# A change to a kernel

A Trainium2 kernel in raw Bass. Each change is traced through the code before it is run; then its result is given, and at the end why.

## The inputs

From the reference program:

~~~python
kernel_name = 'mk_adaln_attn_ffn_d1_seqx_r8_0e911f'
~~~

The reference program's inputs, by name, type and shape:

~~~text
x: float32 [32, 32, 128]
itok_B_0_15: int32 [32]
itok_B_0_2: int32 [32]
L0_cond_weights: float32 [16, 128, 128]
L0_cond_b: float32 [16, 128]
L0_attn_time_decay: float32 [128]
L0_attn_time_first: float32 [128]
L0_attn_time_mix_key: float32 [1, 1, 128]
L0_attn_time_mix_value: float32 [1, 1, 128]
L0_attn_time_mix_receptance: float32 [1, 1, 128]
L0_attn_w_key: float32 [128, 128]
L0_attn_w_value: float32 [128, 128]
L0_attn_w_receptance: float32 [128, 128]
L0_attn_w_output: float32 [128, 128]
L0_attn_rms_key: float32 [128]
L0_attn_rms_value: float32 [128]
L0_attn_rms_receptance: float32 [128]
L0_attn_rms_output: float32 [128]
L0_cond2_W1: float32 [128, 32]
L0_cond2_b1: float32 [32]
L0_cond2_v: float32 [32]
L0_ffn_shared_gate: float32 [128, 352]
L0_ffn_shared_up: float32 [128, 352]
L0_ffn_shared_down: float32 [352, 128]
L0_ffn_routed_gate: float32 [7, 128, 352]
L0_ffn_routed_up: float32 [7, 128, 352]
L0_ffn_routed_down: float32 [7, 352, 128]
L0_ffn_Wr: float32 [128, 7]
L0_ffn_routing_bias: float32 [7]
~~~

## The kernel

This version passes the check below. Parts that the changes do not touch are left out, as marked.

~~~python
from contextlib import ExitStack
import concourse.bass as bass
from concourse import mybir
ALU = mybir.AluOpType
ACT = mybir.ActivationFunctionType
AX_X = mybir.AxisListType.X
F32 = mybir.dt.float32
F32R = mybir.dt.float32r
BF16 = mybir.dt.bfloat16
I32 = mybir.dt.int32
P = 128
B, T, D = 32, 32, 128
SUBJECTS = 16
GATHER = {"vector": (0, 7), "scalar": (7, 14), "gpsimd": (14, 16)}
TILES = B * T // P
HALVES = 2
HB = B // HALVES
HT = TILES // HALVES
N = HB * T
TP = T + 1
HID = 352
CH = [(0, 128), (128, 128), (256, HID - 256)]
NCH = len(CH)
E_ROUTED = 7
E_ALL = E_ROUTED + 1
A_DIM = 32
GU = 2 * HID
PACK = GU + NCH * D
ROUND = 12582912.0
RMS_EPS = 1e-8
TINY = 1e-5
WIDE = 128
BIG = 1e30
COL = {n: i for i, n in enumerate(
    ["decay", "first", "mix_k", "mix_v", "mix_r", "rms_k", "rms_v", "rms_r", "rms_o"])}
def adaln_attention_ffn(nc, x, x_t, subject, prompt_type, cond, cols, attn_w, w1, b1_v,
                        router_w, router_b, experts, out):
    ctx = ExitStack()
    with ctx:
        def sb(name, shape, dt=F32):
            return ctx.enter_context(nc.sbuf_tensor(name, shape, dt))
        def sem(name):
            return ctx.enter_context(nc.semaphore(name))
# ... lines 44 to 48 left out
        vec = sb("vec", [P, len(COL)])
        aw = sb("aw", [P, 4, D])
# ... lines 51 to 57 left out
        ident = sb("ident", [P, P])
        ones = sb("ones", [P, P])
# ... lines 60 to 77 left out
        abs_sum = sb("abs_sum", [P, 4])
        w_mean = sb("w_mean", [P, 4])
        w_scale = sb("w_scale", [P, 4])
        w_back = sb("w_back", [P, 4])
        w_round = sb("w_round", [P, 4, D])
        w_clip = sb("w_clip", [P, 4, D])
        w_q = sb("w_q", [P, 4, D], BF16)
        h_pad = sb("h_pad", [P, HALVES, HB, TP])
        shifted = sb("shifted", [P, HALVES, 3, N])
        mixed = sb("mixed", [P, HALVES, 3, N])
        square = sb("square", [P, HALVES, 3, N])
        weighted = sb("weighted", [P, HALVES, 3, N])
# ... lines 90 to 107 left out
        x2 = sb("x2", [P, TILES, D])
# ... lines 109 to 130 left out
        acc_sb = square[:, :, 0, :]
        final = weighted[:].rearrange("p h m n -> p (h m n)")[:, 0:TILES * D].rearrange(
            "p (n d) -> p n d", n=TILES)
        ps = [ctx.enter_context(nc.psum_tensor(f"ps{i}", [P, 512], F32)) for i in range(8)]
        gate_ps, up_ps, bc_ps, acc_ps = ps[0:2], ps[2:4], ps[4:6], ps[6:8]
        def tiles(ap):
            return ap.rearrange("p (n c) -> p n c", n=HT)
        def steps(ap):
            return ap.rearrange("p (b t) -> p b t", t=T)
        def lane(ap, n):
            return ap.broadcast_to([P, n])
        names = """in_subj in_vec in_aw in_small in_x in_type in_cond stored
            const_ready zeros_ready zero_ready ident_ready one_less_done decay_done log_w_ready scan_ready abs_ready
            tot_ready w_mean_ready w_q_ready back_ready penalty_ready count_ready ptype_ready
            h_ps h_ready shift_ready mix_ready square_ready weighted_ready weighted_r weighted_t sumsq_ready
            meansq_ready rms_ready scale_ready scale_bc quant_ready proj_ready back_bc back_sb
            k_ready eps_ready val_ready newv_ready e2v_ready r_ready exp_r_ready dec_arg_ready new_arg_ready dec_ready new_ready
            old_arg_ready new_u_arg_ready e1_ready e2_ready lead_ready alpha_ready old_v_ready numerator_ready o_ready sq_o wo_ready wo_t sumsq_o meansq_o rms_o scale_o
            bc_o quant_o out_ps x2_ready x2_t_ps x2_t_ready w1_ps tanh_ready score_ps
            soft_arg exp_s blocks_ready pooled_ps y_ready y_hi_ready y_split logit_ps
            exp_l route_ready vec_step pool_step pool_in
            weight_split column_ready expert_used bc_ready yw_ready yw_hi_ready yw_split gu_ready silu_ready
            hid_ready hid_hi_ready hid_split acc_ready acc_out out_t out_ready""".split()
        s = {n: sem(n) for n in names}
        gathered = {k: sem("gathered_" + k) for k in GATHER}
        table = "a subject's number is a row of the table of subjects"
        def gather(name, engine, eng, copy):
            first, end = GATHER[name]
            eng.wait_ge(s["in_subj"], 16)
# ... lines 160 to 173 left out
        def _(sp):
            sp.dma_start(subj[:], subject).then_inc(s["in_subj"], 16)
            sp.dma_start(cond_all[:].rearrange("p s d -> p (s d)"), cond).then_inc(s["in_cond"], 16)
            x_half = x_ch[:].rearrange("p (h b) t -> p h (b t)", h=HALVES)
            sp.dma_start(x_half[:, 0, :], x_t[:, 0:N]).then_inc(in_xt[0], 16)
            sp.dma_start(aw[:].rearrange("p m d -> p (m d)"), attn_w).then_inc(s["in_aw"], 16)
            sp.dma_start(x_half[:, 1, :], x_t[:, N:]).then_inc(in_xt[1], 16)
            for g in range(4):
                sp.dma_start(ptype_i[32 * g:32 * g + 32, :],
                             prompt_type[g:g + 1, :].broadcast_to([32, TILES])
                             ).then_inc(s["in_type"], 16)
            sp.dma_start(x_tok[:], x.rearrange("b t d -> (b t) d").rearrange("(n p) d -> p n d", p=P)
                         ).then_inc(s["in_x"], 16)
            sp.dma_start(w1_sb[:], w1).then_inc(s["in_small"], 16)
            sp.dma_start(b1v[:], b1_v).then_inc(s["in_small"], 16)
            sp.dma_start(wr[:, 0:E_ROUTED], router_w).then_inc(s["in_small"], 16)
            sp.dma_start(rbias[:], router_b.broadcast_to([P, E_ROUTED])).then_inc(s["in_small"], 16)
            for k, (first, end) in GATHER.items():
                sp.wait_ge(gathered[k], HALVES * (end - first))
            for e in range(2):
                sp.dma_start(raw[:, e, :], experts[e]).then_inc(expert_in[e], 16)
            with sp.Fori(0, E_ALL // 2 - 1) as i:
                for b in range(2):
                    sp.wait_ge(s["weight_split"], i * 2 + (b + 1))
                    sp.dma_start(raw[:, b, :], experts[bass.ds(i * 2 + (b + 2), 1)].rearrange(
                        "e p n -> p (e n)")).then_inc(expert_in[b], 16)
            sp.wait_ge(s["out_ready"], 1)
            o_v = out.rearrange("b t d -> (b t) d").rearrange("(n p) d -> p n d", p=P)
            sp.dma_start(o_v[:, 0:HT, :], final[:, 0:HT, :]).then_inc(s["stored"], 16)
            sp.wait_ge(s["out_ready"], 2)
            sp.dma_start(o_v[:, HT:, :], final[:, HT:, :]).then_inc(s["stored"], 16)
            sp.wait_ge(s["stored"], 32)
        @block.gpsimd
        def _(pool):
            step = [0]
            def then(ins):
                step[0] += 1
                ins.then_inc(s["pool_step"], 1)
                pool.wait_ge(s["pool_step"], step[0])
            pool.memset(zeros[:], 0.0).then_inc(s["zeros_ready"], 1)
            pool.memset(ident[:], 0.0).then_inc(s["zero_ready"], 1)
            pool.wait_ge(s["zero_ready"], 1)
            pool.affine_select(out=ident[:], in_=ident[:], compare_op=ALU.not_equal, fill=1.0, base=0,
                               pattern=[[-1, P]], channel_multiplier=1).then_inc(s["ident_ready"], 1)
            pool.memset(ones[:], 1.0).then_inc(s["const_ready"], 1)
            pool.memset(zero_col[:], 0.0).then_inc(s["const_ready"], 1)
            pool.memset(wr[:, E_ROUTED:], 0.0).then_inc(s["const_ready"], 1)
            pool.memset(neg_half[:], -0.5).then_inc(s["const_ready"], 1)
            pool.memset(h_pad[:, :, :, 0:1], 0.0).then_inc(s["const_ready"], 1)
            pool.memset(k_pad[:, :, :, 0:1], 0.0).then_inc(s["const_ready"], 1)
            pool.memset(dec_pad[:, :, :, 0:1], 0.0).then_inc(s["const_ready"], 1)
            pool.memset(new_pad[:, :, :, 0:1], 0.0).then_inc(s["const_ready"], 1)
            pool.memset(newv_pad[:, :, :, 0:1], 0.0).then_inc(s["const_ready"], 1)
            pool.memset(blocks[:], 0.0).then_inc(s["const_ready"], 1)
            pool.wait_ge(s["const_ready"], 10)
            for g in range(4):
                then(pool.iota(diff[32 * g:32 * g + 32, :], pattern=[[1, T]], base=0,
# ... lines 231 to 245 left out
            def term(dst, kind, rows):
                then(pool.tensor_tensor(dst[:], is_kind[:, kind, :].unsqueeze(2).broadcast_to(shape),
                                        rows[:].unsqueeze(1).broadcast_to(shape), ALU.mult))
            term(mask, 0, below)
            term(mask_b, 1, above)
            then(pool.tensor_tensor(mask[:], mask[:], mask_b[:], ALU.add))
            term(mask_b, 2, other)
            then(pool.tensor_tensor(mask[:], mask[:], mask_b[:], ALU.add))
            pool.tensor_scalar(penalty[:], mask[:], BIG, -BIG, ALU.mult, ALU.add
                               ).then_inc(s["penalty_ready"], 1)
            for half in range(HALVES):
                pool.wait_ge(s["mix_ready"], 3 * half + 3)
                pool.tensor_tensor(weighted[:, half, 2, :], mixed[:, half, 2, :],
                                   vec[:, 7:8].broadcast_to([P, N]), ALU.mult
                                   ).then_inc(s["weighted_r"], 1)
            for half in range(HALVES):
                pool.wait_ge(s["meansq_ready"], half + 1)
                pool.tensor_tensor(stat[:, half, 1, :], stat[:, half, 0, :], neg_half[:], ALU.pow
                                   ).then_inc(s["rms_ready"], 1)
            def minus(dst, a, b, done):
                pool.tensor_tensor(dst, a, b, ALU.subtract).then_inc(s[done], 1)
            def wkv_args(half):
                old, new = eps[:, half, :, 0:T], eps[:, half, :, 1:TP]
                pool.wait_ge(s["eps_ready"], half + 1)
                minus(steps(dec_arg[:, half, :]), old, new, "dec_arg_ready")
                minus(steps(new_arg[:, half, :]), k_pad[:, half, :, 1:TP], new, "new_arg_ready")
                pool.wait_ge(s["new_u_arg_ready"], half + 1)
                minus(arg[:, half, 0, :], arg[:, half, 1, :], lead[:, half, :], "old_arg_ready")
            def values(half):
                pool.wait_ge(s["new_ready"], half + 1)
                pool.wait_ge(s["val_ready"], half + 1)
                pool.tensor_tensor(newv_pad[:, half, :, 1:TP], new_pad[:, half, :, 1:TP],
                                   steps(val[:, half, :]), ALU.mult).then_inc(s["newv_ready"], 1)
                pool.wait_ge(s["e2_ready"], half + 1)
                pool.tensor_tensor(prod[:, half, 2, :], e12[:, half, 1, :], val[:, half, :], ALU.mult
                                   ).then_inc(s["e2v_ready"], 1)
# ... lines 282 to 300 left out
            def split(e, pair, b):
                w = raw[:, b, :]
                pool.wait_ge(expert_in[b], (pair + 1) * 16)
                pool.tensor_tensor(w_hi[b][:], w, zero_col[:].broadcast_to([P, PACK]), ALU.add).then_inc(s["pool_in"], 1)
                pool.wait_ge(s["pool_in"], e + 1)
                pool.tensor_tensor(w_lo[b][:], w, w_hi[b][:].bitcast(F32), ALU.subtract
                                   ).then_inc(s["weight_split"], 1)
# ... lines 308 to 314 left out
        def _(act):
# ... lines 316 to 320 left out
            def per_half(f):
                for half in range(HALVES):
                    f(half)
            def shift(half):
                act.wait_ge(s["h_ready"], half + 1)
                act.wait_ge(s["one_less_done"], 1)
                for m in range(3):
                    act.activation(steps(shifted[:, half, m, :]), h_pad[:, half, :, 0:T], ACT.Identity,
                                   scale=one_less[:, m:m + 1]).then_inc(s["shift_ready"], 1)
            def squares(half):
                for m in range(3):
                    act.wait_ge(s["mix_ready"], 3 * half + m + 1)
                    act.activation(square[:, half, m, :], mixed[:, half, m, :], ACT.Square
                                   ).then_inc(s["square_ready"], 1)
# ... lines 335 to 337 left out
            def backs(half):
                for m in range(3):
                    act.wait_ge(s["back_bc"], 3 * half + m + 1)
                    act.activation(back[:, half, m, :], ps[4 * half][:], ACT.Copy
                                   ).then_inc(s["back_sb"], 1)
# ... lines 343 to 360 left out
            def weigh_o(half):
                act.wait_ge(s["o_ready"], half + 1)
                act.activation(square[:, half, 0, :], mixed_o[:, half, :], ACT.Square
                               ).then_inc(s["sq_o"], 1)
                act.activation(weighted[:, half, 0, :], mixed_o[:, half, :], ACT.Identity,
                               scale=vec[:, 8:9]).then_inc(s["wo_ready"], 1)
            per_half(weigh_o)
            def x2_copy(half):
                act.wait_ge(s["x2_t_ps"], half + 1)
                act.activation(x2_t[:, half, :], ps[4 * half + 1][:], ACT.Copy
                               ).then_inc(s["x2_t_ready"], 1)
            def score_tanh(half):
                act.wait_ge(s["w1_ps"], half + 1)
                act.wait_ge(s["in_small"], 64)
                act.activation(tanh_t[:, half, :], ps[4 * half + 2][0:A_DIM, :], ACT.Tanh,
                               bias=b1v[:, 0:1]).then_inc(s["tanh_ready"], 1)
            def softmax(half):
                act.wait_ge(s["soft_arg"], half + 1)
                act.activation(soft[:, half], scores[:, half], ACT.Exp).then_inc(s["exp_s"], 1)
# ... lines 380 to 385 left out
            def y_copy(half):
                act.wait_ge(s["pooled_ps"], half + 1)
                act.activation(y[:, half, :], ps[4 * half + 1][:], ACT.Copy).then_inc(s["y_ready"], 1)
                act.activation(y_hi[:, half, :], ps[4 * half + 1][:], ACT.Copy
                               ).then_inc(s["y_hi_ready"], 1)
# ... lines 391 to 394 left out
            def yw_high(n, b):
                act.wait_ge(s["yw_ready"], n + 1)
                act.activation(yw_hi[b][:], yw, ACT.Copy).then_inc(s["yw_hi_ready"], 1)
            def chunk(q, b, c):
                rows = CH[c][1]
                act.wait_ge(s["gu_ready"], q + 1)
                act.activation(silu[0:rows, b, :], gate_ps[b][0:rows, :], ACT.Silu
                               ).then_inc(s["silu_ready"], 1)
            def high(q, b, c):
                rows = CH[c][1]
                act.wait_ge(s["hid_ready"], q + 1)
                act.activation(hid_hi[c][0:rows, :], hid[0:rows, b, :], ACT.Copy
                               ).then_inc(s["hid_hi_ready"], 1)
            for c in range(NCH):
                chunk(c, c % 2, c)
                if c:
                    high(c - 1, (c - 1) % 2, c - 1)
            def body(i, last):
                for u in range(4):
                    for c in range(NCH):
                        k = NCH * u + c
                        if not (last and u == 3):
                            chunk(i * (4 * NCH) + (k + 3), (k + 3) % 2, c)
                        if last and u == 3 and c == 0:
                            act.wait_ge(s["acc_ready"], 1)
                        if not (last and u == 3 and c > 0):
                            high(i * (4 * NCH) + (k + 2), k % 2, (c + 2) % NCH)
                        if c == 0 and not (last and u >= 2):
                            yw_high(i * 4 + (u + 2), u % 2)
            with act.Fori(0, E_ALL // 2 - 1) as i:
                body(i, False)
            body(E_ALL // 2 - 1, True)
            for half in range(HALVES):
                act.wait_ge(*((s["acc_ready"], 1) if half == 0 else (s["expert_used"], E_ALL)))
                act.activation(acc_sb[:, half, :], acc_ps[half][:], ACT.Copy).then_inc(s["acc_out"], 1)
        @block.vector
        def _(v):
            step = [0]
            def then(ins):
                step[0] += 1
                ins.then_inc(s["vec_step"], 1)
                v.wait_ge(s["vec_step"], step[0])
            def weight_sums():
                v.wait_ge(s["in_aw"], 16)
                v.tensor_reduce(abs_sum[:], aw[:], AX_X, ALU.add, apply_absolute_value=True
                                ).then_inc(s["abs_ready"], 1)
            def note(ins):
                step[0] += 1
                ins.then_inc(s["vec_step"], 1)
                return step[0]
            gather("vector", mybir.EngineType.DVE, v, v.tensor_copy)
# ... lines 446 to 449 left out
            v.wait_ge(s["decay_done"], 1)
            v.tensor_scalar(log_w[:], decay[:], -1.0, None, ALU.mult).then_inc(s["log_w_ready"], 1)
            v.wait_ge(s["log_w_ready"], 1)
            v.wait_ge(s["const_ready"], 10)
            then(v.tensor_scalar(scan_w[:, :, 1:TP], h_pad[:, 0, :, 0:1].broadcast_to([P, HB, T]),
                                 log_w[:, 0:1], None, ALU.add))
            v.memset(scan_w[:, :, 0:1], -BIG).then_inc(s["scan_ready"], 1)
            def per_half(f):
                for half in range(HALVES):
                    f(half)
            def h_out(half):
                v.wait_ge(s["h_ps"], half + 1)
                v.tensor_tensor(h_pad[:, half, :, 1:TP], steps(ps[4 * half][:]),
                                cond_w[:, half * HB:(half + 1) * HB, D:D + 1].broadcast_to([P, HB, T]),
                                ALU.add).then_inc(s["h_ready"], 1)
            def mix(half):
                v.wait_ge(s["h_ready"], half + 1)
                for m in range(3):
                    v.wait_ge(s["shift_ready"], 3 * half + m + 1)
                    v.scalar_tensor_tensor(out=steps(mixed[:, half, m, :]), in0=h_pad[:, half, :, 1:TP],
                                           scalar=vec[:, 2 + m:3 + m], in1=steps(shifted[:, half, m, :]),
                                           op0=ALU.mult, op1=ALU.add).then_inc(s["mix_ready"], 1)
            def weigh(half):
                for m in range(2):
                    v.wait_ge(s["mix_ready"], 3 * half + m + 1)
                    v.tensor_scalar(weighted[:, half, m, :], mixed[:, half, m, :], vec[:, 5 + m:6 + m],
                                    None, ALU.mult).then_inc(s["weighted_ready"], 1)
            h_out(0)
            mix(0)
            v.wait_ge(s["tot_ready"], 1)
            v.tensor_scalar(w_mean[:], ps[7][:, 0:4], 1.0 / (D * D), TINY, ALU.mult, ALU.max
                            ).then_inc(s["w_mean_ready"], 1)
            h_out(1)
            weigh(0)
            mix(1)
            weigh(1)
            def mean_squares(half, n, sumsq, meansq_sem):
                v.wait_ge(sumsq[0], half + 1)
                v.tensor_scalar(stat[:, half, 0, 0:n], sumsq[1], 1.0 / D, RMS_EPS, ALU.mult, ALU.add
                                ).then_inc(meansq_sem, 1)
            def peaks(half, n, turned):
                for m in range(n // HT):
                    v.wait_ge(turned, n // HT * half + m + 1)
                    last = v.tensor_reduce(stat[:, half, 2, HT * m:HT * m + HT],
                                           tiles(ps[4 * half + 1 + m][:]), AX_X, ALU.max,
                                           apply_absolute_value=True)
                then(last)
            def scale_rows(half, n, rms_sem, back_w, done):
                st = stat[:, half]
                v.wait_ge(rms_sem, half + 1)
                then(v.tensor_tensor(st[:, 3, 0:n], st[:, 2, 0:n], st[:, 1, 0:n], ALU.mult))
                then(v.tensor_scalar(st[:, 4, 0:n], st[:, 3, 0:n], TINY, None, ALU.max))
                then(v.reciprocal(st[:, 5, 0:n], st[:, 4, 0:n]))
                v.scalar_tensor_tensor(out=st[:, 6, 0:n], in0=st[:, 1, 0:n], scalar=127.0,
                                       in1=st[:, 5, 0:n], op0=ALU.mult, op1=ALU.mult).then_inc(done, 1)
                v.tensor_tensor(st[:, 7, 0:n].rearrange("p (m n) -> p m n", n=HT),
                                st[:, 4, 0:n].rearrange("p (m n) -> p m n", n=HT), back_w,
                                ALU.mult).then_inc(done, 1)
            def quantise_weights():
                v.wait_ge(s["w_mean_ready"], 1)
                then(v.reciprocal(w_scale[:], w_mean[:]))
                v.tensor_scalar(w_back[:], w_mean[:], 1.0 / 127.0, None, ALU.mult).then_inc(s["back_ready"], 1)
                for m in range(4):
                    last = v.tensor_scalar(w_round[:, m, :], aw[:, m, :], w_scale[:, m:m + 1], ROUND,
                                           ALU.mult, ALU.add)
                then(last)
                then(v.tensor_scalar(w_clip[:], w_round[:], -ROUND, 1.0, ALU.add, ALU.min))
                v.tensor_scalar(w_q[:], w_clip[:], -1.0, None, ALU.max).then_inc(s["w_q_ready"], 1)
            for half in range(HALVES):
                mean_squares(half, 3 * HT, (s["sumsq_ready"], ps[4 * half][:, 0:3 * HT]),
                             s["meansq_ready"])
                peaks(half, 3 * HT, s["weighted_t"])
                if half == 0:
                    quantise_weights()
            v.wait_ge(s["back_ready"], 1)
            for half in range(HALVES):
                scale_rows(half, 3 * HT, s["rms_ready"],
                           w_back[:, 0:3].unsqueeze(2).broadcast_to([P, 3, HT]), s["scale_ready"])
            def quantise(half):
                got = [0] * 3
                for m in range(4):
                    if m < 3:
                        v.wait_ge(s["scale_bc"], 3 * half + m + 1)
                        v.wait_ge(*((s["weighted_ready"], 2 * half + m + 1) if m < 2 else
                                    (s["weighted_r"], half + 1)))
                        got[m] = note(v.tensor_tensor(scaled[:, half, m, :], weighted[:, half, m, :],
                                                      ps[4 * half + 1 + m][:], ALU.mult))
                    if m:
                        v.wait_ge(s["vec_step"], got[m - 1])
                        v.tensor_scalar(quant[:, half, m - 1, :], scaled[:, half, m - 1, :], ROUND, -ROUND,
                                        ALU.add, ALU.add).then_inc(s["quant_ready"], 1)
# ... lines 541 to 589 left out
            def wkv_quotient(half, divisor):
                pr = prod[:, half]
                v.wait_ge(s["vec_step"], divisor)
                then(v.reciprocal(pr[:, 0, :], pr[:, 3, :]))
                v.wait_ge(s["numerator_ready"], half + 1)
                v.tensor_tensor(mixed_o[:, half, :], pr[:, 1, :], pr[:, 0, :], ALU.mult
                                ).then_inc(s["o_ready"], 1)
            def mean_squares_o(half):
                mean_squares(half, HT, (s["sumsq_o"], ps[4 * half][:, 0:HT]), s["meansq_o"])
            def scale_rows_o(half):
                scale_rows(half, HT, s["rms_o"], w_back[:, 3:4].unsqueeze(2).broadcast_to([P, 1, HT]),
                           s["scale_o"])
            def quantise_o(half):
                v.wait_ge(s["bc_o"], half + 1)
                then(v.tensor_tensor(scaled[:, half, 0, :], weighted[:, half, 0, :],
                                     ps[4 * half + 2][:], ALU.mult))
                v.tensor_scalar(quant[:, half, 0, :], scaled[:, half, 0, :], ROUND, -ROUND,
                                ALU.add, ALU.add).then_inc(s["quant_o"], 1)
            def residual(half):
                v.wait_ge(s["out_ps"], half + 1)
                v.wait_ge(s["in_x"], 16)
                for n in range(HT):
                    t = half * HT + n
                    last = v.scalar_tensor_tensor(out=x2[:, t, :], in0=ps[4 * half + 3][:, n * D:(n + 1) * D],
                                                  scalar=stat[:, half, 7, n:n + 1], in1=x_tok[:, t, :],
                                                  op0=ALU.mult, op1=ALU.add)
                last.then_inc(s["x2_ready"], 1)
# ... lines 617 to 658 left out
            def y_low(half):
                v.wait_ge(s["y_hi_ready"], half + 1)
                v.tensor_tensor(y_lo[:, half, :], y[:, half, :], y_hi[:, half, :].bitcast(F32),
                                ALU.subtract).then_inc(s["y_split"], 1)
# ... lines 663 to 665 left out
            def over(k):
                return gt[:, k, :].unsqueeze(2).broadcast_to(wide)
# ... lines 668 to 678 left out
            def largest(k, probs):
                then(v.tensor_reduce(gt[:, k, :], ge[:, probs], AX_X, ALU.max))
                then(v.tensor_tensor(ge[:, 4], ge[:, probs], over(k), ALU.is_equal))
                return note(v.tensor_tensor(ge[:, 4], ge[:, 4], rk, ALU.mult))
            def place(k, ranked):
                v.wait_ge(s["vec_step"], ranked)
                then(v.tensor_reduce(gt[:, 2 + k, :], ge[:, 4], AX_X, ALU.max))
                return note(v.tensor_tensor(ge[:, 5 + 2 * k], rk, over(2 + k), ALU.is_equal))
# ... lines 687 to 695 left out
            def yw_product(n, b):
                v.wait_ge(s["bc_ready"], n - 1)
                v.wait_ge(s["yw_split"], n - 1)
                v.tensor_tensor(yw, y[:, b, :], bc_ps[b][:], ALU.mult).then_inc(s["yw_ready"], 1)
            def yw_low(n, b):
                v.wait_ge(s["yw_hi_ready"], n - 1)
                v.tensor_tensor(yw_lo[b][:], yw, yw_hi[b][:].bitcast(F32), ALU.subtract
                                ).then_inc(s["yw_split"], 1)
            def product(q, b, c):
                rows = CH[c][1]
                v.wait_ge(s["silu_ready"], q + 1)
                if not isinstance(q, int) or q > 1:
                    v.wait_ge(s["hid_split"], q - 1)
                v.tensor_tensor(hid[0:rows, b, :], silu[0:rows, b, :], up_ps[b][0:rows, :], ALU.mult
                                ).then_inc(s["hid_ready"], 1)
            def low(q, b, c):
                rows = CH[c][1]
                v.wait_ge(s["hid_hi_ready"], q + 1)
                v.tensor_tensor(hid_lo[c][0:rows, :], hid[0:rows, b, :],
                                hid_hi[c][0:rows, :].bitcast(F32), ALU.subtract
                                ).then_inc(s["hid_split"], 1)
            def column(e, half):
                v.tensor_copy(route_col[:, half, :].unsqueeze(2),
                              route[:, half * HT:(half + 1) * HT, bass.ds(e - 1, 1)]
                              ).then_inc(s["column_ready"], 1)
# ... lines 721 to 728 left out
            low(0, 0, 0)
            v.wait_ge(s["vec_step"], second)
            route_weights()
            column(1, 0)
            product(2, 0, 2)
            low(1, 1, 1)
            def body(i, last):
                for u in range(4):
                    for c in range(NCH):
                        k = NCH * u + c
                        if not (last and u == 3):
                            product(i * (4 * NCH) + (k + 3), (k + 3) % 2, c)
                        if c == 0 and not (last and u >= 2):
                            yw_product(i * 4 + (u + 2), u % 2)
                            if not (last and u >= 1):
                                column(i * 2 + (u + 3) // 2, (u + 3) % 2)
                        if c == 1 and not (last and u >= 2):
                            yw_low(i * 4 + (u + 2), u % 2)
                        if not (last and u == 3 and c > 0):
                            low(i * (4 * NCH) + (k + 2), k % 2, (c + 2) % NCH)
            with v.Fori(0, E_ALL // 2 - 1) as i:
                body(i, False)
            body(E_ALL // 2 - 1, True)
            for half in range(HALVES):
                v.wait_ge(s["out_t"], half + 1)
                v.tensor_tensor(final[:, half * HT:(half + 1) * HT, :], tiles(ps[half][:]),
                                x2[:, half * HT:(half + 1) * HT, :], ALU.add
                                ).then_inc(s["out_ready"], 1)
        @block.tensor
        def _(pe):
            def per_half(f):
                for half in range(HALVES):
                    f(half)
            def spread(bank, column):
                for n in range(HT):
                    last = pe.transpose(bank[:, n * P:(n + 1) * P], lane(column(n), P), ident[:])
                return last
            def keep_warm(bank, count):
                for _ in range(count):
                    pe.matmul(bank[:], zeros[:, 0:P], zeros[:], start=True, stop=True)
            pe.wait_ge(s["zeros_ready"], 1)
            keep_warm(ps[6], 15)
            def cond_product(half):
                pe.wait_ge(in_xt[half], 16)
                for k, (first, end) in GATHER.items():
                    pe.wait_ge(gathered[k], (half + 1) * (end - first))
                for j in reversed(range(HB)):
                    b, j0 = half * HB + j, max(0, j + 1 - WIDE // T)
                    last = pe.matmul(ps[4 * half][:, j0 * T:(j + 1) * T], cond_w[:, b, 0:D],
                                     x_ch[:, half * HB + j0:b + 1, :], start=True, stop=True)
                last.then_inc(s["h_ps"], 1)
            cond_product(0)
            pe.wait_ge(s["abs_ready"], 1)
            pe.wait_ge(s["const_ready"], 10)
            pe.matmul(ps[7][:, 0:4], ones[:], abs_sum[:], start=True, stop=True).then_inc(s["tot_ready"], 1)
            cond_product(1)
            pe.wait_ge(s["ident_ready"], 1)
            def sum_squares(bank, column, squares):
                for n in range(HT):
                    at = column + n
                    last = pe.matmul(bank[:, at:at + WIDE], squares[:, n * P:(n + 1) * P],
                                     ones[:, 0:WIDE], start=True, stop=True)
                return last
            def turn(half):
                for m in range(3):
                    pe.wait_ge(s["square_ready"], 3 * half + m + 1)
                    last = sum_squares(ps[4 * half], m * HT, square[:, half, m, :])
                    if m == 2:
                        last.then_inc(s["sumsq_ready"], 1)
                    pe.wait_ge(*((s["weighted_ready"], 2 * half + m + 1) if m < 2 else
                                 (s["weighted_r"], half + 1)))
                    for n in range(HT):
                        last = pe.transpose(ps[4 * half + 1 + m][:, n * P:(n + 1) * P],
                                            weighted[:, half, m, n * P:(n + 1) * P], ident[:])
                    last.then_inc(s["weighted_t"], 1)
            turn(0)
            pe.wait_ge(s["w_mean_ready"], 1)
            turn(1)
            pe.wait_ge(s["meansq_ready"], 1)
            keep_warm(ps[0], 8)
            def scale_out(half):
                pe.wait_ge(s["scale_ready"], 2 * half + 2)
                for m in range(3):
                    spread(ps[4 * half + 1 + m],
                           lambda n: stat[:, half, 6, m * HT + n:m * HT + n + 1]
                           ).then_inc(s["scale_bc"], 1)
            per_half(scale_out)
            def project(half):
                pe.wait_ge(s["w_q_ready"], 1)
                for m in range(3):
                    if m:
# ... lines 820 to 823 left out
                    pe.matmul(ps[4 * half + 1 + m][:], w_q[:, m, :], quant[:, half, m, :],
                              start=True, stop=True).then_inc(s["proj_ready"], 1)
            per_half(project)
            def turn_o(half):
                pe.wait_ge(s["sq_o"], half + 1)
                sum_squares(ps[4 * half], 0, square[:, half, 0, :]).then_inc(s["sumsq_o"], 1)
                pe.wait_ge(s["wo_ready"], half + 1)
                for n in range(HT):
                    last = pe.transpose(ps[4 * half + 1][:, n * P:(n + 1) * P],
                                        weighted[:, half, 0, n * P:(n + 1) * P], ident[:])
                last.then_inc(s["wo_t"], 1)
            def scale_out_o(half):
                pe.wait_ge(s["scale_o"], 2 * half + 2)
                spread(ps[4 * half + 2], lambda n: stat[:, half, 6, n:n + 1]).then_inc(s["bc_o"], 1)
            def project_o(half):
                pe.wait_ge(s["quant_o"], half + 1)
                for n in range(HT):
                    last = pe.matmul(ps[4 * half + 3][:, n * D:(n + 1) * D],
                                     quant[:, half, 0, n * P:(n + 1) * P], w_q[:, 3, :],
                                     start=True, stop=True)
                last.then_inc(s["out_ps"], 1)
            def x2_turn(half):
                pe.wait_ge(s["x2_ready"], half + 1)
                for n in range(HT):
                    last = pe.transpose(ps[4 * half + 1][:, n * P:(n + 1) * P], x2[:, half * HT + n, :],
                                        ident[:])
                last.then_inc(s["x2_t_ps"], 1)
            def score(half):
                pe.wait_ge(s["in_small"], 64)
                pe.wait_ge(s["x2_t_ready"], half + 1)
                pe.matmul(ps[4 * half + 2][0:A_DIM, :], w1_sb[:], x2_t[:, half, :], start=True, stop=True
                          ).then_inc(s["w1_ps"], 1)
            def score_rows(half):
                pe.wait_ge(s["tanh_ready"], half + 1)
                pe.matmul(ps[4 * half][:], b1v[:, 1:2].broadcast_to([A_DIM, P]), tanh_t[:, half, :],
                          start=True, stop=True).then_inc(s["score_ps"], 1)
            def pooled(half):
                pe.wait_ge(s["blocks_ready"], half + 1)
                for n in range(HT):
                    last = pe.matmul(ps[4 * half + 1][:, n * P:(n + 1) * P], x2[:, half * HT + n, :],
                                     blocks[:, half, n, :], start=True, stop=True)
                last.then_inc(s["pooled_ps"], 1)
# ... lines 866 to 898 left out
            def spread_route(n, half):
                pe.wait_ge(s["column_ready"], n - 1)
                spread(bc_ps[half], lambda t: route_col[:, half, t:t + 1]).then_inc(s["bc_ready"], 1)
            def three(bank, lhs, rhs, start, stop):
                for k, (a, b) in enumerate(((0, 0), (0, 1), (1, 0))):
                    last = pe.matmul(bank, lhs[a], rhs[b], start=start and k == 0, stop=stop and k == 2,
                                     skip_group_check=not start)
                return last
            def gate_up(buf, w, half, c, up_in):
                at, rows = CH[c]
                three(gate_ps[buf][0:rows, :], (w_hi[w][:, at:at + rows], w_lo[w][:, at:at + rows]),
                      (y_hi[:, half, :], y_lo[:, half, :]), True, True)
                at += HID
                three(up_ps[buf][0:rows, :], (w_hi[w][:, at:at + rows], w_lo[w][:, at:at + rows]),
                      up_in, True, True).then_inc(s["gu_ready"], 1)
            def down(w, half, c, stop):
                rows = CH[c][1]
                at = GU + c * D
                return three(acc_ps[half][:], (w_hi[w][0:rows, at:at + D], w_lo[w][0:rows, at:at + D]),
                             (hid_hi[c][0:rows, :], hid_lo[c][0:rows, :]), False, stop)
            pe.wait_ge(s["y_split"], 1)
            pe.wait_ge(s["weight_split"], 1)
            for c in range(NCH):
                if c == 2:
                    pe.wait_ge(s["hid_ready"], 1)
                gate_up(c % 2, 0, 0, c, (y_hi[:, 0, :], y_lo[:, 0, :]))
            def body(i, last_body):
                for u in range(4):
                    w, half = u // 2, u % 2
                    final_unit = last_body and u == 3
                    nw, nhalf = ((u + 1) // 2) % 2, (u + 1) % 2
                    for c in range(NCH):
                        q = NCH * u + c
                        if not final_unit:
                            if c == 0:
                                pe.wait_ge(s["weight_split"], i * 2 + ((u + 1) // 2 + 1))
                                pe.wait_ge(s["yw_split"], i * 4 + (u + 1))
                            pe.wait_ge(s["hid_ready"], i * (4 * NCH) + (q + 2))
                            gate_up((q + 3) % 2, nw, nhalf, c, (yw_hi[nhalf][:], yw_lo[nhalf][:]))
                        if c == 0 and not (last_body and u >= 2):
                            pe.wait_ge(s["yw_ready"], i * 4 + (u + 1))
                            spread_route(i * 4 + (u + 2), u % 2)
                        pe.wait_ge(s["hid_split"], i * (4 * NCH) + (q + 1))
                        done = last_body and u >= 2 and c == NCH - 1
                        last = down(w, half, c, done)
                        if u % 2 == 1 and c == NCH - 1:
                            last.then_inc(s["expert_used"], 1)
                        elif done:
                            last.then_inc(s["acc_ready"], 1)
            with pe.Fori(0, E_ALL // 2 - 1) as i:
                body(i, False)
            body(E_ALL // 2 - 1, True)
            def out_turn(half):
                pe.wait_ge(s["acc_out"], half + 1)
                for n in range(HT):
                    last = pe.transpose(ps[half][:, n * P:(n + 1) * P], acc_sb[:, half, n * P:(n + 1) * P],
                                        ident[:])
                last.then_inc(s["out_t"], 1)
            per_half(out_turn)
def kernel(**inputs):
    import numpy as np
    import concourse.bacc as bacc
    from concourse.bass_utils import run_bass_kernel_spmd as run
    a = {k: np.asarray(v) for k, v in inputs.items()}
    attn = [a["L0_attn_" + n] for n in ("w_key", "w_value", "w_receptance", "w_output")]
    def experts_of(kind):
        return np.concatenate([a["L0_ffn_shared_" + kind][None], a["L0_ffn_routed_" + kind]])
    down = experts_of("down")
    padded = np.zeros((E_ALL, NCH * P, D), down.dtype)
    padded[:, :HID] = down
    arrays = {
        "x": a["x"],
        "x_t": a["x"].reshape(B * T, D).T,
        "subject": a["itok_B_0_15"].reshape(1, B),
        "prompt_type": a["itok_B_0_2"].reshape(TILES, 4).T,
        "cond": np.concatenate([a["L0_cond_weights"], a["L0_cond_b"][:, :, None]], axis=2
                               ).transpose(1, 0, 2).reshape(D, SUBJECTS * (D + 1)),
        "cols": np.stack([a["L0_attn_" + n].reshape(D) for n in (
            "time_decay", "time_first", "time_mix_key", "time_mix_value", "time_mix_receptance",
            "rms_key", "rms_value", "rms_receptance", "rms_output")], axis=1),
        "attn_w": np.concatenate([w.T for w in attn], axis=1),
        "w1": a["L0_cond2_W1"],
        "b1_v": np.stack([a["L0_cond2_b1"], a["L0_cond2_v"]], axis=1),
        "router_w": a["L0_ffn_Wr"],
        "router_b": a["L0_ffn_routing_bias"].reshape(1, E_ROUTED),
        "experts": np.concatenate(
            [experts_of("gate"), experts_of("up"),
             padded.reshape(E_ALL, NCH, P, D).transpose(0, 2, 1, 3).reshape(E_ALL, P, NCH * D)], axis=2),
    }
    nc = bacc.Bacc("TRN2", target_bir_lowering=False, num_devices=1)
    feed, args = {}, []
    for name, value in arrays.items():
        value = np.ascontiguousarray(value)
        feed["in_" + name] = value
        args.append(nc.dram_tensor("in_" + name, value.shape, mybir.dt.from_np(value.dtype),
                                   kind="ExternalInput").ap())
    out = nc.dram_tensor("out_0", (B, T, D), F32, kind="ExternalOutput").ap()
    adaln_attention_ffn(nc, *args, out)
    return run(nc, [feed], core_ids=[0]).results[0]["out_0"]
~~~

## The check

Each version is built for the chip and then run in the instruction-level simulator with its race detector on. The run must end, and the outputs must be finite and agree with the reference within bounds. A version can fail by a data race, a semaphore race, a deadlock, NaN or inf, wrong values, a read of memory that it has not written, or a refusal by the build. The simulator fills memory that was never written with NaN and refuses most reads of bytes that still belong to an earlier tile.

## Change 1, to the kernel above

~~~diff
--- before.py
+++ after.py
@@ -142,7 +142,7 @@
         names = """in_subj in_vec in_aw in_small in_x in_type in_cond stored
             const_ready zeros_ready zero_ready ident_ready one_less_done decay_done log_w_ready scan_ready abs_ready
             tot_ready w_mean_ready w_q_ready back_ready penalty_ready count_ready ptype_ready
-            h_ps h_ready shift_ready mix_ready square_ready weighted_ready weighted_r weighted_t sumsq_ready
+            h_ps h_ready shift_ready mix_ready square_ready weighted_ready weighted_vr weighted_t sumsq_ready
             meansq_ready rms_ready scale_ready scale_bc quant_ready proj_ready back_bc back_sb
             k_ready eps_ready val_ready newv_ready e2v_ready r_ready exp_r_ready dec_arg_ready new_arg_ready dec_ready new_ready
             old_arg_ready new_u_arg_ready e1_ready e2_ready lead_ready alpha_ready old_v_ready numerator_ready o_ready sq_o wo_ready wo_t sumsq_o meansq_o rms_o scale_o
@@ -201,8 +201,10 @@
             o_v = out.rearrange("b t d -> (b t) d").rearrange("(n p) d -> p n d", p=P)
             sp.dma_start(o_v[:, 0:HT, :], final[:, 0:HT, :]).then_inc(s["stored"], 16)
             sp.wait_ge(s["out_ready"], 2)
-            sp.dma_start(o_v[:, HT:, :], final[:, HT:, :]).then_inc(s["stored"], 16)
-            sp.wait_ge(s["stored"], 32)
+            sp.dma_start(o_v[:, HT:HT + HT // 2, :], final[:, HT:HT + HT // 2, :]).then_inc(s["stored"], 16)
+            sp.wait_ge(s["out_ready"], 3)
+            sp.dma_start(o_v[:, HT + HT // 2:, :], final[:, HT + HT // 2:, :]).then_inc(s["stored"], 16)
+            sp.wait_ge(s["stored"], 48)
         @block.gpsimd
         def _(pool):
             step = [0]
@@ -254,10 +256,11 @@
             pool.tensor_scalar(penalty[:], mask[:], BIG, -BIG, ALU.mult, ALU.add
                                ).then_inc(s["penalty_ready"], 1)
             for half in range(HALVES):
-                pool.wait_ge(s["mix_ready"], 3 * half + 3)
-                pool.tensor_tensor(weighted[:, half, 2, :], mixed[:, half, 2, :],
-                                   vec[:, 7:8].broadcast_to([P, N]), ALU.mult
-                                   ).then_inc(s["weighted_r"], 1)
+                for m in (1, 2):
+                    pool.wait_ge(s["mix_ready"], 3 * half + m + 1)
+                    pool.tensor_tensor(weighted[:, half, m, :], mixed[:, half, m, :],
+                                       vec[:, 5 + m:6 + m].broadcast_to([P, N]), ALU.mult
+                                       ).then_inc(s["weighted_vr"], 1)
             for half in range(HALVES):
                 pool.wait_ge(s["meansq_ready"], half + 1)
                 pool.tensor_tensor(stat[:, half, 1, :], stat[:, half, 0, :], neg_half[:], ALU.pow
@@ -424,9 +427,11 @@
             with act.Fori(0, E_ALL // 2 - 1) as i:
                 body(i, False)
             body(E_ALL // 2 - 1, True)
-            for half in range(HALVES):
-                act.wait_ge(*((s["acc_ready"], 1) if half == 0 else (s["expert_used"], E_ALL)))
-                act.activation(acc_sb[:, half, :], acc_ps[half][:], ACT.Copy).then_inc(s["acc_out"], 1)
+            act.activation(acc_sb[:, 0, :], acc_ps[0][:], ACT.Copy).then_inc(s["acc_out"], 1)
+            act.wait_ge(s["expert_used"], E_ALL)
+            for k in range(2):
+                part = slice(k * (N // 2), (k + 1) * (N // 2))
+                act.activation(acc_sb[:, 1, part], acc_ps[1][:, part], ACT.Copy).then_inc(s["acc_out"], 1)
         @block.vector
         def _(v):
             step = [0]
@@ -470,15 +475,21 @@
                                            scalar=vec[:, 2 + m:3 + m], in1=steps(shifted[:, half, m, :]),
                                            op0=ALU.mult, op1=ALU.add).then_inc(s["mix_ready"], 1)
             def weigh(half):
-                for m in range(2):
-                    v.wait_ge(s["mix_ready"], 3 * half + m + 1)
-                    v.tensor_scalar(weighted[:, half, m, :], mixed[:, half, m, :], vec[:, 5 + m:6 + m],
-                                    None, ALU.mult).then_inc(s["weighted_ready"], 1)
-            h_out(0)
-            mix(0)
+                v.wait_ge(s["mix_ready"], 3 * half + 1)
+                v.tensor_scalar(weighted[:, half, 0, :], mixed[:, half, 0, :], vec[:, 5:6],
+                                None, ALU.mult).then_inc(s["weighted_ready"], 1)
             v.wait_ge(s["tot_ready"], 1)
             v.tensor_scalar(w_mean[:], ps[7][:, 0:4], 1.0 / (D * D), TINY, ALU.mult, ALU.max
                             ).then_inc(s["w_mean_ready"], 1)
+            v.wait_ge(s["w_mean_ready"], 1)
+            then(v.reciprocal(w_scale[:], w_mean[:]))
+            v.tensor_scalar(w_back[:], w_mean[:], 1.0 / 127.0, None, ALU.mult).then_inc(s["back_ready"], 1)
+            for m in range(4):
+                last = v.tensor_scalar(w_round[:, m, :], aw[:, m, :], w_scale[:, m:m + 1], ROUND,
+                                       ALU.mult, ALU.add)
+            rounded = note(last)
+            h_out(0)
+            mix(0)
             h_out(1)
             weigh(0)
             mix(1)
@@ -505,22 +516,14 @@
                 v.tensor_tensor(st[:, 7, 0:n].rearrange("p (m n) -> p m n", n=HT),
                                 st[:, 4, 0:n].rearrange("p (m n) -> p m n", n=HT), back_w,
                                 ALU.mult).then_inc(done, 1)
-            def quantise_weights():
-                v.wait_ge(s["w_mean_ready"], 1)
-                then(v.reciprocal(w_scale[:], w_mean[:]))
-                v.tensor_scalar(w_back[:], w_mean[:], 1.0 / 127.0, None, ALU.mult).then_inc(s["back_ready"], 1)
-                for m in range(4):
-                    last = v.tensor_scalar(w_round[:, m, :], aw[:, m, :], w_scale[:, m:m + 1], ROUND,
-                                           ALU.mult, ALU.add)
-                then(last)
-                then(v.tensor_scalar(w_clip[:], w_round[:], -ROUND, 1.0, ALU.add, ALU.min))
-                v.tensor_scalar(w_q[:], w_clip[:], -1.0, None, ALU.max).then_inc(s["w_q_ready"], 1)
             for half in range(HALVES):
                 mean_squares(half, 3 * HT, (s["sumsq_ready"], ps[4 * half][:, 0:3 * HT]),
                              s["meansq_ready"])
                 peaks(half, 3 * HT, s["weighted_t"])
                 if half == 0:
-                    quantise_weights()
+                    v.wait_ge(s["vec_step"], rounded)
+                    then(v.tensor_scalar(w_clip[:], w_round[:], -ROUND, 1.0, ALU.add, ALU.min))
+                    v.tensor_scalar(w_q[:], w_clip[:], -1.0, None, ALU.max).then_inc(s["w_q_ready"], 1)
             v.wait_ge(s["back_ready"], 1)
             for half in range(HALVES):
                 scale_rows(half, 3 * HT, s["rms_ready"],
@@ -530,8 +533,8 @@
                 for m in range(4):
                     if m < 3:
                         v.wait_ge(s["scale_bc"], 3 * half + m + 1)
-                        v.wait_ge(*((s["weighted_ready"], 2 * half + m + 1) if m < 2 else
-                                    (s["weighted_r"], half + 1)))
+                        v.wait_ge(*((s["weighted_vr"], 2 * half + m) if m else
+                                    (s["weighted_ready"], half + 1)))
                         got[m] = note(v.tensor_tensor(scaled[:, half, m, :], weighted[:, half, m, :],
                                                       ps[4 * half + 1 + m][:], ALU.mult))
                     if m:
@@ -749,11 +752,13 @@
             with v.Fori(0, E_ALL // 2 - 1) as i:
                 body(i, False)
             body(E_ALL // 2 - 1, True)
-            for half in range(HALVES):
-                v.wait_ge(s["out_t"], half + 1)
-                v.tensor_tensor(final[:, half * HT:(half + 1) * HT, :], tiles(ps[half][:]),
-                                x2[:, half * HT:(half + 1) * HT, :], ALU.add
-                                ).then_inc(s["out_ready"], 1)
+            def add_residual(bank, turned, first, end):
+                v.wait_ge(s["out_t"], turned)
+                v.tensor_tensor(final[:, first:end, :], tiles(bank[:])[:, first % HT:first % HT + end - first, :],
+                                x2[:, first:end, :], ALU.add).then_inc(s["out_ready"], 1)
+            add_residual(ps[0], 1, 0, HT)
+            add_residual(ps[1], 2, HT, HT + HT // 2)
+            add_residual(ps[2], 3, HT + HT // 2, TILES)
         @block.tensor
         def _(pe):
             def per_half(f):
@@ -773,15 +778,16 @@
                 for k, (first, end) in GATHER.items():
                     pe.wait_ge(gathered[k], (half + 1) * (end - first))
                 for j in reversed(range(HB)):
+                    if half == 0 and j == HB // 2:
+                        pe.wait_ge(s["abs_ready"], 1)
+                        pe.wait_ge(s["const_ready"], 10)
+                        pe.matmul(ps[7][:, 0:4], ones[:], abs_sum[:], start=True, stop=True
+                                  ).then_inc(s["tot_ready"], 1)
                     b, j0 = half * HB + j, max(0, j + 1 - WIDE // T)
                     last = pe.matmul(ps[4 * half][:, j0 * T:(j + 1) * T], cond_w[:, b, 0:D],
                                      x_ch[:, half * HB + j0:b + 1, :], start=True, stop=True)
                 last.then_inc(s["h_ps"], 1)
-            cond_product(0)
-            pe.wait_ge(s["abs_ready"], 1)
-            pe.wait_ge(s["const_ready"], 10)
-            pe.matmul(ps[7][:, 0:4], ones[:], abs_sum[:], start=True, stop=True).then_inc(s["tot_ready"], 1)
-            cond_product(1)
+            per_half(cond_product)
             pe.wait_ge(s["ident_ready"], 1)
             def sum_squares(bank, column, squares):
                 for n in range(HT):
@@ -795,8 +801,8 @@
                     last = sum_squares(ps[4 * half], m * HT, square[:, half, m, :])
                     if m == 2:
                         last.then_inc(s["sumsq_ready"], 1)
-                    pe.wait_ge(*((s["weighted_ready"], 2 * half + m + 1) if m < 2 else
-                                 (s["weighted_r"], half + 1)))
+                    pe.wait_ge(*((s["weighted_vr"], 2 * half + m) if m else
+                                 (s["weighted_ready"], half + 1)))
                     for n in range(HT):
                         last = pe.transpose(ps[4 * half + 1 + m][:, n * P:(n + 1) * P],
                                             weighted[:, half, m, n * P:(n + 1) * P], ident[:])
@@ -922,6 +928,11 @@
                 if c == 2:
                     pe.wait_ge(s["hid_ready"], 1)
                 gate_up(c % 2, 0, 0, c, (y_hi[:, 0, :], y_lo[:, 0, :]))
+            def out_turn(bank, half, first, end):
+                for n in range(first, end):
+                    last = pe.transpose(bank[:, n * P:(n + 1) * P], acc_sb[:, half, n * P:(n + 1) * P],
+                                        ident[:])
+                last.then_inc(s["out_t"], 1)
             def body(i, last_body):
                 for u in range(4):
                     w, half = u // 2, u % 2
@@ -938,6 +949,9 @@
                         if c == 0 and not (last_body and u >= 2):
                             pe.wait_ge(s["yw_ready"], i * 4 + (u + 1))
                             spread_route(i * 4 + (u + 2), u % 2)
+                        if final_unit and c == NCH - 1:
+                            pe.wait_ge(s["acc_out"], 1)
+                            out_turn(ps[0], 0, 0, HT)
                         pe.wait_ge(s["hid_split"], i * (4 * NCH) + (q + 1))
                         done = last_body and u >= 2 and c == NCH - 1
                         last = down(w, half, c, done)
@@ -948,13 +962,10 @@
             with pe.Fori(0, E_ALL // 2 - 1) as i:
                 body(i, False)
             body(E_ALL // 2 - 1, True)
-            def out_turn(half):
-                pe.wait_ge(s["acc_out"], half + 1)
-                for n in range(HT):
-                    last = pe.transpose(ps[half][:, n * P:(n + 1) * P], acc_sb[:, half, n * P:(n + 1) * P],
-                                        ident[:])
-                last.then_inc(s["out_t"], 1)
-            per_half(out_turn)
+            pe.wait_ge(s["acc_out"], 2)
+            out_turn(ps[1], 1, 0, HT // 2)
+            pe.wait_ge(s["acc_out"], 3)
+            out_turn(ps[2], 1, HT // 2, HT)
 def kernel(**inputs):
     import numpy as np
     import concourse.bacc as bacc
~~~

### Trace

1. Hunks in order.
 - Names: semaphore `weighted_r` becomes `weighted_vr`.
 - SP: the second store is cut in two, waiting on `out_ready` 2 and 3, `stored` to 48.
 - Pool: also makes `weighted[:, half, 1, :]`, with `weighted_vr`.
 - ACT tail: half 0 loses its own `acc_ready` wait; half 1 is copied from ps[7] in two column parts.
 - DVE front: `weigh` keeps m=0 only; `w_mean`, `w_scale`, `w_back`, `w_round` move before `h_out(0)`.
 - DVE later: `quantise_weights` goes; clip and `w_q` stay in the half loop.
 - `quantise`: waits renumbered.
 - DVE tail: `add_residual` on ps[0], ps[1], ps[2].
 - PE: the `tot_ready` matmul into ps[7] moves inside `cond_product(0)`; `turn` waits renumbered; `out_turn` takes a bank, and its ps[0] call moves into the last unit.

2. Values: B*T/P = 1024/128 = 8 tiles, HT = 4, N = 512, HB = 16, E_ALL = 8. The last body has i = 3.

3. SP. `out_ready` rises only by DVE, once per `add_residual`: 1, 2, 3. The stores cover tiles 0:4, 4:6, 6:8, so all eight once. Three increments of 16 give 48, and the final wait asks for all 48, the full total; the Trainium skill (DMA page) says only the full count means that the data has landed. The count agrees.

4. `weighted_vr`. Pool order is half 0 m=1, m=2, half 1 m=1, m=2, giving 1, 2, 3, 4. Waits `2 * half + m`: 1, 2, 3, 4. `weighted_ready` is raised by DVE once per half, and the waits are `half + 1`. Each producer is one engine. Does some unprinted line still name `weighted_r`? The printed users are all changed, and left-out lines are untouched ones; none printed shows such a use.

5. Pool's new product: `vec[:, 5 + m:6 + m]` at m=1 is column 6, `rms_v`, the column DVE used before. `mix_ready` 3*half+m+1 is 2 and 3, then 5 and 6, matching the six increments of `mix`. DVE's own `mix` read `vec` before raising it, so `vec` has landed. All operands are SBUF, legal for Pool. Could Pool stall a needed producer? Its next work waits for `meansq_ready`, which needs PE's `turn`, which needs `weighted_vr`, already behind it. No cycle.

6. Reuse of those bytes. `mixed[:, half, 1, :]` is now read by Pool; any later DVE overwrite comes after `quantise` has waited for `weighted_vr` 2*half+1. `final` overlays the first 1024 columns of `weighted`, which include half 0, m=1; Pool wrote it, PE and DVE read it after `weighted_vr` 1, and `final` is written far later on DVE. Ordered.

7. DVE front. Does waiting for `tot_ready` before `h_out(0)` deadlock? PE at half 0 runs j = 15 down to 8, then waits `abs_ready` and `const_ready` 10. `weight_sums` has no printed call; in the old order its call had to precede the `tot_ready` wait, and the printed lines between `decay_done` and that wait hold none, so it lies before. It waits only for `in_aw`. Pool raises `const_ready` ten times from memsets. None of this needs `h_ps`. The gather's body is left out; in the new program PE waits for `gathered` just as before.

8. ps[7]. The matmul writes columns 0:4; DVE reads them after `tot_ready`. The next PE writer is `turn(1)` at m=2 (4+1+2 = 7), behind `pe.wait_ge(s["w_mean_ready"], 1)`. The surrounding cond matmuls are in ps[0], each a complete start/stop group, so an inserted group in another bank clears nothing there. `last` after the loop is still the j=0 matmul, so `h_ps` is right.

9. Weight quantisation. `w_mean` is waited for by `w_mean_ready`; `w_scale` by `then`; `aw` was waited for in `weight_sums` on the same engine. `rounded = note(last)` stores some step r. Until its wait, `peaks(0)` issues `then(last)`, step r+1 and a wait for r+1. All increments come from DVE, whose queue the skill's tensor-engine page calls strict FIFO, so r's instruction has finished when the later wait passes. `w_clip` then sees all four slices. `w_back` raises `back_ready`, which is waited for before `scale_rows`.

10. ACT tail. Who covers ps[6] before `acc_sb[:, 0, :]` is copied? The body still holds `if last and u == 3 and c == 0: act.wait_ge(s["acc_ready"], 1)`. `acc_ready` is raised only by PE at u=2, c=2 (at u=3 the branch takes `expert_used`). So the ps[6] sum is complete. `expert_used` reaches 2 per trip, 8 after four, so ps[7] is complete before its two copies. Parts 0:256 and 256:512 feed blocks n=0,1 and n=2,3.

11. New wait inside the last unit: `pe.wait_ge(s["acc_out"], 1)` at u=3, c=2. ACT reaches the copy after `high(47)`, needing `hid_ready` 48, so DVE `product(47)`, done at its u=2, c=2, needing `silu_ready` 48 and `hid_split` 46. `gate_up` 47 is PE's own u=2, c=2 (q=8, 36+8+3 = 47), earlier in PE's order. `hid_split` 46 is DVE's `low(45)`, issued one slot before at u=2, c=1 (36+7+2 = 45), needing `hid_hi_ready` 46 from ACT at the same slot. `acc_ready` needs `hid_split` 45 only. No cycle: PE's held `down` is needed by nobody ahead of the copy.

12. Banks of the turned blocks. ps[0] is `gate_ps[0]`, last used for q=46. PE waited at u=3, c=1 for `hid_split` 36+10+1 = 47, which is `low(46)`, behind product 46, behind silu 46. So ACT's read of ps[0] and DVE's read of ps[2] (`up_ps[0]`) are finished. ps[1] (q=47) is free after `hid_split` 48, waited for before the last `down`, ahead of `out_turn(ps[1], ...)`. The transposes into ps[0] interleave with the open sum in ps[7]: another bank, and the PSUM page makes the zero region one bank.

13. Concurrent access at the end. DVE reads ps[0] after `out_t` 1 while PE writes ps[7]; reads ps[1] after 2 while PE may write ps[2]; ACT reads ps[7] with no PE writer left after `expert_used` 8. No two engines share a bank.

14. `add_residual` slices: first=0 gives 0:4; first=4, end=6 gives 0:2; first=6, end=8 gives 2:4 of ps[2], columns 256:512, exactly what `out_turn(ps[2], 1, 2, 4)` wrote. No unwritten column is read.

15. `out_t` 1 no longer implies that the last `down` has completed, so `final`'s first half is written while PE still reads `hid_hi`, `hid_lo`, `w_hi`, `w_lo`. Their declarations are left out; no printed line places them in `weighted`.

16. Weighing: no count, bank or slice disagrees. The riskiest access is the early PE transpose into ps[0], closed by the `hid_split` 47 wait at u=3, c=1, with `acc_out` 1 for its source. The forecast is that this version passes, with the unseen aliases of step 15 as the remaining doubt.

Verdict before the run: it passes the check (chance of passing: 88 in 100).

### Result

The version passed the check.

## Why change 1 passed

A near version failed with a data race:

~~~text
PsumBankConflict: PSUM bank conflict (core 0): Activation READ(ps7) and the earlier DVE READ(ps7) both use PSUM bank 7, partitions 0-31, and nothing orders them: the earlier instruction is DVE instruction #313 and engine Activation is only synchronized with DVE instructions through #311.
Prior Instruction I-1351 : DVE TensorCopy wait:S[expert_used]>=8 out=[dt.float32@square_set+1792:[[3072, 128], [1, 256]]] in=[dt.float32@ps7_set+256:[[512, 128], [1, 256]]]  update:S[acc_out_v]++1
[cut]
~~~

From that version to this one (the hunks that bear on the fault; 3 others are left out):

~~~diff
--- before.py
+++ after.py
@@ -430,5 +430,7 @@
             act.activation(acc_sb[:, 0, :], acc_ps[0][:], ACT.Copy).then_inc(s["acc_out"], 1)
             act.wait_ge(s["expert_used"], E_ALL)
-            act.activation(acc_sb[:, 1, 0:N // 2], acc_ps[1][:, 0:N // 2], ACT.Copy).then_inc(s["acc_out"], 1)
+            for k in range(2):
+                part = slice(k * (N // 2), (k + 1) * (N // 2))
+                act.activation(acc_sb[:, 1, part], acc_ps[1][:, part], ACT.Copy).then_inc(s["acc_out"], 1)
         @block.vector
         def _(v):
@@ -751,14 +753,11 @@
                 body(i, False)
             body(E_ALL // 2 - 1, True)
-            def add_residual(turned, first, end):
+            def add_residual(bank, turned, first, end):
                 v.wait_ge(s["out_t"], turned)
-                half = first // HT
-                v.tensor_tensor(final[:, first:end, :], tiles(ps[half][:])[:, first % HT:first % HT + end - first, :],
+                v.tensor_tensor(final[:, first:end, :], tiles(bank[:])[:, first % HT:first % HT + end - first, :],
                                 x2[:, first:end, :], ALU.add).then_inc(s["out_ready"], 1)
-            add_residual(1, 0, HT)
-            v.wait_ge(s["expert_used"], E_ALL)
-            v.tensor_copy(acc_sb[:, 1, N // 2:], acc_ps[1][:, N // 2:]).then_inc(s["acc_out_v"], 1)
-            add_residual(2, HT, HT + HT // 2)
-            add_residual(3, HT + HT // 2, TILES)
+            add_residual(ps[0], 1, 0, HT)
+            add_residual(ps[1], 2, HT, HT + HT // 2)
+            add_residual(ps[2], 3, HT + HT // 2, TILES)
         @block.tensor
         def _(pe):
@@ -965,7 +964,7 @@
             body(E_ALL // 2 - 1, True)
             pe.wait_ge(s["acc_out"], 2)
-            out_turn(1, 0, HT // 2)
-            pe.wait_ge(s["acc_out_v"], 1)
-            out_turn(1, HT // 2, HT)
+            out_turn(ps[1], 1, 0, HT // 2)
+            pe.wait_ge(s["acc_out"], 3)
+            out_turn(ps[2], 1, HT // 2, HT)
 def kernel(**inputs):
     import numpy as np
~~~

The easiest place to break was the copy of `acc_ps[1]`, which is ps[7], after the last expert. In the near version ACT took columns 0:256 and DVE took `acc_ps[1][:, N // 2:]`. Both waited for `expert_used` to reach 8, which orders each after PE but not one against the other. The message names that pair: Activation READ(ps7) against the earlier DVE READ(ps7), bank 7, with DVE instruction #313 unordered against ACT, which is synchronised only through #311. Disjoint columns and two reads do not help. The PSUM page in the Trainium skill states the rule: two engines on one bank and quadrant at once collide, "reads against reads included".

Here `for k in range(2):` puts both parts on ACT, so ps[7] has one reader, and PE's last write to it is covered by `act.wait_ge(s["expert_used"], E_ALL)`.

Moving the last two blocks to `out_turn(ps[2], 1, HT // 2, HT)` also lets PE write ps[2] while DVE adds from ps[1]. In the near version both used ps[1]; a second conflict there is likely but not run.

The early `out_turn(ps[0], 0, 0, HT)` is safe: ps[0] was last filled for q=46, and PE has waited for `hid_split` 47 at u=3, c=1.

On a chip. No chip run of this version is shown, and a pass in the simulator leaves that open.

The trace in hindsight. The forecast was right. Steps 10, 12 and 13 decided it: ps[7] complete at `expert_used` 8 and read by ACT alone, ps[0] to ps[2] free before reuse. Step 13 asserts that no two engines share a bank without naming the ACT and DVE read pair that broke the near version.

Step 11 is false in "`acc_ready` needs `hid_split` 45 only": PE at u=2, c=2 also waits for `hid_ready` 36+8+2 = 46 before `gate_up`. The absence of a cycle still holds.

Step 7 is false in "j = 15 down to 8, then waits": the waits stand under `if half == 0 and j == HB // 2:`, ahead of that pass's own matmul, so only j = 15 down to 9 run first. Neither wait depends on j = 8, so its conclusion stands.

Step 6 (later overwrites of `mixed`), step 7 (the unprinted call of `weight_sums`, inferred) and step 15 (the places of `hid_hi` and `w_hi`) rested on left-out lines. The pass settles, for the simulator, step 4's doubt over the old name and step 15's over overlap.

To carry over. When the evacuation of one PSUM bank is cut into column parts, check that both parts run on one engine or are ordered, since two reads of disjoint columns in one bank and quadrant still conflict; check likewise that the bank PE writes next is not the one DVE is still reading.
